# A change to a kernel

A Trainium2 kernel in raw Bass. Each change is traced through the code before it is run; then its result is given, and at the end why.

## The inputs

From the reference program:

~~~python
kernel_name = 'mk_flamingo_gated_d4_seqx_r8_c6f1cf'
~~~

The reference program's inputs, by name, type and shape:

~~~text
x: float32 [4, 256, 128]
ctx_1024: float32 [4, 256, 128]
mask_BxSxS2_bk0: bool [4, 256, 256]
g_xattn: float32 [4]
g_ffn: float32 [4]
L0_xattn_Wq: float32 [128, 128]
L0_xattn_Wk: float32 [128, 128]
L0_xattn_Wv: float32 [128, 128]
L0_xattn_Wo: float32 [128, 128]
L0_ffn_W_Q: float32 [128, 128]
L0_ffn_W_K: float32 [128, 128]
L0_ffn_W_O: float32 [128, 128]
L0_ffn_W_inv: float32 [128, 128]
L0_ffn_V_fwd: float32 [8, 128, 64]
L0_ffn_W_fwd: float32 [8, 128, 64]
L0_ffn_U_fwd: float32 [8, 128, 64]
L0_ffn_b_fwd: float32 [8, 128]
L0_ffn_V_inv: float32 [8, 128, 64]
L0_ffn_W_inv_exp: float32 [8, 128, 64]
L0_ffn_U_inv: float32 [8, 128, 64]
L0_ffn_b_inv: float32 [8, 128]
L0_ffn_router_w1: float32 [128, 128]
L0_ffn_router_b1: float32 [128]
L0_ffn_router_w2: float32 [8, 128]
L0_ffn_router_b2: float32 [8]
L0_ffn_alpha_bi: float32 []
L0_ffn_expert_bias: float32 [8]
L1_xattn_Wq: float32 [1024, 128]
L1_xattn_Wkv: float32 [2048, 128]
L1_xattn_Wo: float32 [128, 1024]
L1_xattn_nbias: float32 [1]
L1_ffn_centroids: float32 [8, 128]
L1_ffn_gamma: float32 [8, 128]
L1_ffn_beta: float32 [8, 128]
L1_ffn_W1: float32 [8, 512, 128]
L1_ffn_b1: float32 [8, 512]
L1_ffn_W2: float32 [8, 128, 512]
L1_ffn_b2: float32 [8, 128]
L2_ffn_kernel: float32 [128, 128]
L2_ffn_bias: float32 [128]
L2_ffn_a: float32 [128, 16]
L2_ffn_b: float32 [16, 128]
L3_xattn_ln_l_w: float32 [128]
L3_xattn_ln_l_b: float32 [128]
L3_xattn_ln_c_w: float32 [128]
L3_xattn_ln_c_b: float32 [128]
L3_xattn_Wq: float32 [128, 1024]
L3_xattn_Wkv: float32 [128, 2048]
L3_xattn_Wo: float32 [1024, 128]
L3_xattn_bo: float32 [128]
L3_ffn_gate_w: float32 [8, 128]
L3_ffn_gate_k: float32 [8, 128, 512]
L3_ffn_up_k: float32 [8, 128, 512]
L3_ffn_down_k: float32 [8, 512, 128]
L3_ffn_sh_gate: float32 [128, 256]
L3_ffn_sh_up: float32 [128, 256]
L3_ffn_sh_down: float32 [256, 128]
~~~

## The kernel

This version passes the check below. Parts that the changes do not touch are left out, as marked.

~~~python
from contextlib import ExitStack
import numpy as np
import concourse.bass as bass
from concourse import mybir
F32 = mybir.dt.float32
F32R = mybir.dt.float32r
U8 = mybir.dt.uint8
ALU = mybir.AluOpType
ACT = mybir.ActivationFunctionType
AX = mybir.AxisListType
P = 128
B, S, D = 4, 256, 128
T = B * S
NT = T // P
H = 16
HALF = 512
E = 8
BLK = 32
GH = P // BLK
NG = H // GH
DH8 = D // H
DH = 64
NQ = 4
# ... lines 24 to 43 left out
W_A = 2 * P
W_F0 = 4 * P
W_B = 4 * QW
W_F1 = 1024
W_F3 = 1536
W_SH = 768
NF = 4
class Order:
    def __init__(self, eng, sem):
        self.eng, self.sem = eng, sem
# ... lines 54 to 67 left out
    def wait(self):
        self.eng.wait_ge(self.sem, self.base if self.i is None else self.i * self.per + (self.base + self.local))
    def step(self, ins):
        self.done(ins)
        self.wait()
START = 4
class Signal:
    def __init__(self, sem, per, passes):
        self.sem, self.per, self.passes = sem, per, passes
    def at(self, call, i, k):
        return i * self.per + (call * self.per * self.passes + k + START)
def build(nc, x, ctx_tok, ctx_t, mask, small, wa0, wf0, wb1, wf1, wa2, wb3, wf3, out):
    stack = ExitStack()
    with stack:
        def sb(name, shape, dt=F32):
            return stack.enter_context(nc.sbuf_tensor(name, shape, dt))
        def sem(name):
            return stack.enter_context(nc.semaphore(name))
        sm = sb("small_operands", [P, N_SMALL])
        res = sb("residual", [P, NT, D])
        xn = sb("normed_tokens", [P, NT, D])
# ... lines 89 to 93 left out
        ch = sb("context_t_high", [P, T], F32R)
        cl = sb("context_t_low", [P, T], F32R)
# ... lines 96 to 107 left out
        raw_a = sb("raw_a", [P, E * W_F1])
        raw_b = sb("raw_b", [P, E * W_F3 + W_SH])
        RA0, RF0 = 0, NG * W_A
        RB3 = 0
        RB1, RA2, CAP = 0, NQ * W_B, NQ * W_B + NG * W_A
        cap = raw_b[:, CAP:CAP + B * 2 * S].rearrange("p (b k q) -> p b k q", b=B, k=2)
        NWF, NWR = 8192, 9472
        wf = sb("work", [P, NWF])
        wr = sb("work_split", [P, NWR], F32R)
        def col(name, a=0, n=None):
            at, width = SMALL[name]
            return sm[:, at + a:at + (width if n is None else a + n)]
        ident = col("ident")
        ps = stack.enter_context(nc.psum_tensor("banks", [P, 8, HALF], F32))
        def bank(i, n=1):
# ... lines 123 to 129 left out
        ld = {n: sem("loaded_" + n) for n in ("x", "x1", "ctx_t", "ctx_tok", "small", "rest", "mask", "a0", "f0", "b1", "f1", "a2", "b3", "f3")}
# ... lines 131 to 134 left out
        s_ctx = sem("context_split")
        s_ve = sem("ln_variance_ready")
        s_pow = sem("ln_power_ready")
        s_xn = sem("ln_tile_ready")
        s_xt = sem("ln_half_transposed")
        s_xf = sem("ln_half_copied")
        s_xs = sem("ln_half_split")
# ... lines 142 to 148 left out
        def signals(prefix, passes, **per):
            return {k: Signal(sem(f"{prefix}_{k}"), n, passes) for k, n in per.items()}
        def splits(m):
            return m - (m > 6)
        def norm_sums(dve, order, n, h, src):
# ... lines 154 to 164 left out
            nc.vector.tensor_scalar(z.ve[:, at], z.mv[:, at, 1], EPS, None, ALU.add).then_inc(s_ve, 1)
        def norm_tiles(dve, order, n, h, src, dst):
            z = Z[n == 5]
            at = slice(4 * h, 4 * h + 4)
            dve.wait_ge(s_ve, 2 * n + h + 1)
            dve.wait_ge(s_pow, 2 * n + h + 1)
            order.step(nc.vector.tensor_tensor(rt[:, :], z.rs[:, at], z.rs[:, at], ALU.mult))
            order.step(nc.vector.scalar_tensor_tensor(out=rt[:, :], in0=rt[:, :], scalar=-0.5, in1=z.ve[:, at],
                                                      op0=ALU.mult, op1=ALU.mult))
            order.step(nc.vector.scalar_tensor_tensor(out=z.rs[:, at], in0=rt[:, :], scalar=1.5, in1=z.rs[:, at],
                                                      op0=ALU.add, op1=ALU.mult))
            for t in range(4 * h, 4 * h + 4):
                nc.vector.tensor_scalar(dst[:, t, :], src[:, t, :], z.mv[:, t, 0:1], z.rs[:, t:t + 1],
                                        ALU.subtract, ALU.mult).then_inc(s_xn, 1)
        def norm_dve_tokens(dve, order, n, src, dst, meanwhile=None, tail=None, first=0):
            for h in range(first, 2):
# ... lines 181 to 197 stand in the diff
                    last = nc.tensor.transpose(ps[:, k + h, (t % 4) * P:(t % 4 + 1) * P], src[:, t, :], ident)
                last.then_inc(s_xt, 1)
        def norm_act(act, m, f32=True, high=None, w=None, b=None, k=6):
            for h in range(2):
                act.wait_ge(s_xt, 2 * m + h + 1)
                act.wait_ge(s_xs, 2 * splits(m))
                if f32 and w is None:
# ... lines 205 to 210 left out
        def norm_dve_split(dve, order, m, hi, lo, from_bank=True, k=6):
            for h in range(2):
                dve.wait_ge(s_xf, 2 * m + h + 1)
                src = bank(k + h) if from_bank else half(xf, h)
                if not from_bank:
                    order.step(nc.vector.tensor_copy(half(hi, h), src))
                nc.vector.tensor_tensor(half(lo, h), src, half(hi, h).bitcast(F32), ALU.subtract).then_inc(s_xs, 1)
# ... lines 218 to 231 left out
        def back_half(dve, order, r, n, h, signal=None):
            dve.wait_ge(s_rt, 2 * r + h + 1)
            t = res[:, 4 * h:4 * h + 4, :].rearrange("p t d -> p (t d)")
            ins = nc.vector.scalar_tensor_tensor(out=t, in0=bank(6 + h), scalar=gate[:, n:n + 1], in1=t,
                                                 op0=ALU.mult, op1=ALU.add)
            if signal is None:
                order.step(ins)
            else:
                ins.then_inc(signal, 1)
        A = signals("a", NG, w=2, q=4, hi=4, y=4, km=8, v=2, mx=16, red=16, m2=2, mt=2, yf=2, s=8, p=8, pv=8,
                    raw=2, rt=2, att=2)
# ... lines 243 to 265 left out
        def small_pe(pe, c, m):
            def at(i, name, k):
                pe.wait_ge(A[name].sem, A[name].at(c, i, k))
            def project(i, x, k):
# ... lines 270 to 273 left out
                src = (half(ch, h), half(cl, h)) if k else (half(xh, h), half(xl, h))
                mm3(bank(5), (a_wh[:, k * P:(k + 1) * P], a_wl[:, k * P:(k + 1) * P]), src).then_inc(A["q"].sem, 1)
# ... lines 276 to 356 left out
        def small_act(act, c):
            if c == 0:
                act.wait_ge(s_va, 1)
            else:
                act.wait_ge(ld["ctx_tok"], 16)
# ... lines 362 to 365 left out
            def high(i, x, k, used=True):
# ... lines 367 to 369 left out
                nc.scalar.activation(half(a_hi, k), bank(5), ACT.Copy).then_inc(A["hi"].sem, 1)
            def value_tiles(i, x):
                t = slice(4 * (x % 2), 4 * (x % 2) + 4)
                nc.scalar.activation(a_vg[:, t, :, 0:DH8],
                                     vsrc[:, t, bass.ds((i + x // 2) * BLK, BLK)].rearrange("p t (j d) -> p t j d", j=GH),
                                     ACT.Copy).then_inc(A["v"].sem, 1)
            def slot(i, x, asking, projecting, maxing):
# ... lines 377 to 385 left out
                nc.scalar.activation(half(a_raw, x % 2), bank(4), ACT.Copy).then_inc(A["raw"].sem, 1)
# ... lines 387 to 403 left out
        def small_weights(dve, c, i, raw, r0, loaded=None):
# ... lines 405 to 410 left out
        def small_dve(dve, order, c, raw, r0, before_last=None):
            def at(i, name, k):
                dve.wait_ge(A[name].sem, A[name].at(c, i, k))
            def stack(i, x, k):
                at(i, "hi", 2 * x + k + 1)
                nc.vector.scalar_tensor_tensor(out=half((a_y, a_ky)[k], x % 2), in0=half(a_hi, k).bitcast(F32),
                                               scalar=col(("lo_q", "lo_k")[k]), in1=bank(5),
                                               op0=ALU.mult, op1=ALU.add).then_inc(A["y"].sem, 1)
            def masked_keys(i, x, heads=range(GH)):
                at(i, "y", 2 * x + 2)
                for j in heads:
                    nc.vector.tensor_scalar(half(a_km[j], x % 2), half(a_ky, x % 2).bitcast(F32), col("one_rows"),
                                            col("head", j, 1), ALU.add, ALU.mult).then_inc(A["km"].sem, 1)
# ... lines 424 to 501 left out
        def small_out_act(act):
            for h in range(2):
                act.wait_ge(s_ot, h + 1)
                nc.scalar.activation(half(a_att_t, h), bank(h), ACT.Copy).then_inc(s_oc, 1)
        class Count:
            def __init__(self, name, total):
                self.sem, self.total = sem("w_" + name), total
            def wait(self, eng, c, n):
                if n > 0:
                    eng.wait_ge(self.sem, c * self.total + n)
        NG8 = 8 * NQ
        LAST = NQ - 1
        W = {n: Count(n, t) for n, t in dict(
            w=2 * NQ, qk=NG8, eh=NG8, el=NG8, vp=4 * NQ, va=4 * NQ, s=NG8, y=NG8, p=NG8, ps=NG8, pv=NG8, pvc=4 * NQ,
# ... lines 516 to 522 stand in the diff
        w_side = [t[:, a:a + 4096] for t, a in ((raw_b, 8192), (raw_a, 4096))]
        w_rb = [s[:, 0:2048] for s in w_side]
        w_rows = nc.dram_tensor("reciprocal_rows", (2 * 8, S), F32, kind="Internal").ap()
        w_pv = [[[t[:, a + 512 * k:a + 512 * (k + 1)] for k in range(4)] for t, a in ((wf, 6144), (s, 2048))]
# ... lines 527 to 538 left out
        def wide_pe(pe, c, m, raw, r0):
            def at(name, n):
                W[name].wait(pe, c, n)
            def project(x):
# ... lines 543 to 545 left out
                for n in range(2):
                    w = [t[:, n * QW + p * P:n * QW + (p + 1) * P] for t in w_w[i % 2]]
                    src = (half(ch, h), half(cl, h)) if n else (half(xh, h), half(xl, h))
                    mm3(bank(6 + n), w, src).then_inc(W["qk"].sem, 1)
# ... lines 550 to 607 left out
            def body(i):
                ahead = i < LAST
                for g in range(8):
                    x = 4 * i + g // 2
                    values(8 * i + g)
                    if g < 6 or ahead:
                        scores(8 * i + g + 2)
                    if g == 0:
                        at("va", 4 * i + 4)
                    if g % 2 == 0 and (g < 4 or ahead):
                        if g == 6:
                            at("va", 4 * i + 6)
                        project(x + 2)
                    if g % 2 == 1:
                        denominators(x)
                    if g == 5 and ahead:
                        at("el", 2 * (x + 2) + 2)
# ... lines 625 to 630 stand in the diff
                        output(i - 1, 0)
                    if g == 6 and not ahead:
                        output(i - 1, 1)
                if ahead:
                    if i:
                        output(i - 1, 1)
                    else:
                        at("el", 2 * (4 * i + 5) + 2)
                    for h in range(2):
                        at("acc", 2 * (i - 1) + h + 1)
# ... lines 641 to 655 stand in the diff
            def at(name, n):
                W[name].wait(act, c, n)
            def high(x):
# ... lines 659 to 661 left out
                nc.scalar.activation(half(w_q[0], h), bank(6), ACT.Copy).then_inc(W["eh"].sem, 1)
                at("qk", 2 * x + 2)
                nc.scalar.activation(half(w_k[0], h), bank(7), ACT.Copy).then_inc(W["eh"].sem, 1)
            def sums(x):
                at("pv", 2 * x + 2)
                at("o", 2 * (x // 4 - 2) + x % 2 + 1)
                nc.scalar.activation(w_pv[c][x // 4 % 2][x % 4], bank(4), ACT.Copy).then_inc(W["pvc"].sem, 1)
            def value_tiles(n, k):
# ... lines 670 to 673 left out
                nc.scalar.activation(w_v[:, 2 * m:2 * m + 2, :].rearrange("p t c -> p (t c)"),
                                     bank(k), ACT.Copy).then_inc(W["va"].sem, 1)
# ... lines 676 to 679 left out
            def body(i):
                ahead = i < LAST
                for g in range(8):
                    x = 4 * i + g // 2
                    if g % 2:
                        sums(x)
                    elif g < 4 or ahead:
                        high(x + 2)
                    if g < 6 or ahead:
                        weights(8 * i + g + 2)
                    if ahead and g == 5:
                        value_tiles(4 * i + 4, 6)
                        value_tiles(4 * i + 5, 7)
                if ahead:
                    value_tiles(4 * i + 6, 6)
                    value_tiles(4 * i + 7, 7)
# ... lines 696 to 703 left out
        def wide_pool(pool, c):
            def add(g):
# ... lines 706 to 708 left out
                nc.gpsimd.tensor_tensor(w_ps[g % 2].rearrange("p (h q) -> p h q", h=2), v[:, :, 0, :],
                                        v[:, :, 1, :], ALU.add).then_inc(W["ps"].sem, 1)
# ... lines 711 to 731 left out
        def wide_weights(dve, c, i, raw, r0, loaded=None):
            if loaded is not None:
                dve.wait_ge(loaded, 16)
            wide_weights_high(dve, c, i, raw, r0)
            wide_weights_low(dve, c, i, raw, r0)
        def wide_weights_high(dve, c, i, raw, r0):
            qkv = raw[:, i * W_B + r0:i * W_B + r0 + 3 * QW]
            W["qk"].wait(dve, c, 8 * (i - 1))
            nc.vector.tensor_copy(w_w[i % 2][0], qkv).then_inc(W["w"].sem, 1)
        def wide_weights_low(dve, c, i, raw, r0):
# ... lines 742 to 748 stand in the diff
                h = x % 2
# ... lines 750 to 783 left out
            def add(i, h):
                at("o", 2 * i + h + 1)
                at("acc", 2 * i + h)
                r = xn[:, 4 * h:4 * h + 4, :].rearrange("p t d -> p (t d)")
                nc.vector.tensor_tensor(r, r, bank(6 + h), ALU.add).then_inc(W["acc"].sem, 1)
            def body(i):
                ahead = i < LAST
                for g in range(8):
# ... lines 792 to 797 stand in the diff
                        wide_weights_high(dve, c, i + 1, raw, r0)
                    if g == 3 and ahead:
                        wide_weights_low(dve, c, i + 1, raw, r0)
                    if ahead:
                        if g == 7:
                            reciprocal(i)
                            if i:
                                add(i - 1, 0)
                                add(i - 1, 1)
                    else:
                        if g % 2 == 0 and g:
                            normalise(g // 2 - 1)
                        if g == 4:
# ... lines 811 to 816 stand in the diff
                    add(i, 0)
                    normalise(3)
                    between()
# ... lines 820 to 825 stand in the diff
                body(i)
        def tokens_in(dve, order, n, src, halves=(0, 1)):
            for h in halves:
                r = res[:, 4 * h:4 * h + 4, :].rearrange("p t d -> p (t d)")
                s = src[:, 4 * h:4 * h + 4, :].rearrange("p t d -> p (t d)")
                order.done(nc.vector.scalar_tensor_tensor(out=r, in0=s, scalar=gate[:, n:n + 1], in1=r,
                                                          op0=ALU.mult, op1=ALU.add))
# ... lines 833 to 842 left out
        def split_stack(order, w, at, last=False):
# ... lines 844 to 859 left out
        stk = stk_t[:, :, :]
        s_lg, s_lx, s_le, s_st, s_sk, s_wt = [sem(n) for n in (
# ... lines 862 to 869 left out
        def softmax_act(act, n, scale=1.0, src=lg, dst=ex):
            act.wait_ge(s_lx, n + 1)
            nc.scalar.activation(dst, src, ACT.Exp, scale=scale).then_inc(s_le, 1)
        def logits_pe(src, w, k, at=0, ready=None):
            for t in range(NT):
                if ready is not None and t % 4 == 0:
# ... lines 876 to 889 stand in the diff
        f_c = (wr[:, 4096:5120], wr[:, 5120:6144])
        f_wt = wr[:, 6144:7168]
        f_vw = [(wr[:, 640 * b:640 * b + 256], wr[:, 640 * b + 256:640 * b + 512]) for b in range(4)]
        f_sel = [wr[:, 640 * b + 512:640 * b + 640] for b in range(4)]
        f_cum = wf[:, 0:1024]
        f_xs = [wf[:, 1024 + 512 * k:1536 + 512 * k] for k in range(2)]
        f_z = [wf[:, 2048 + 512 * k:2560 + 512 * k] for k in range(2)]
# ... lines 897 to 905 left out
        def f0_compose_pe(pe):
            for k, n in enumerate(("W_Q", "W_K")):
                nc.tensor.matmul(ps[:, 5, k * P:(k + 1) * P], col("W_inv"), col(n), start=True, stop=True)
            nc.tensor.matmul(ps[:, 5, 2 * P:3 * P], col("W_Q"), col("router_w1"), start=True, stop=True).then_inc(s_fm, 1)
            pe.wait_ge(ld["f0"], 16)
# ... lines 911 to 914 left out
            nc.tensor.matmul(ps[:, 5, 0:P], f_inv[0], col("router_w1"), start=True, stop=True).then_inc(s_fm, 1)
# ... lines 916 to 918 left out
        def f0_compose_act(act):
            act.wait_ge(s_fm, 1)
            nc.scalar.activation(wf[:, 6464:6848], ps[:, 5, 0:3 * P], ACT.Copy).then_inc(s_fd, 1)
            for k in range(2):
                act.wait_ge(s_fm, 2 + k)
                nc.scalar.activation(f_raw[:, :, 0, k * P:(k + 1) * P], bank(k).rearrange("p (k c) -> p k c", k=NKT),
                                     ACT.Copy).then_inc(s_fd, 1)
            act.wait_ge(s_fm, 4)
            nc.scalar.activation(f_r[1], ps[:, 5, 0:P], ACT.Copy).then_inc(s_fd, 1)
            for k in range(2):
                act.wait_ge(s_fm, 5 + k)
                nc.scalar.activation(f_raw[:, :, 1, k * P:(k + 1) * P], bank(2 + k).rearrange("p (k c) -> p k c", k=NKT),
                                     ACT.Copy).then_inc(s_fd, 1)
        def f0_pe(pe, m):
# ... lines 933 to 963 left out
            def body(i, ahead):
                for n in range(4):
                    out(i, n)
                    if n < 2 or ahead:
                        products(i, n + 2)
                        routed(i, n + 2)
# ... lines 970 to 974 left out
            pe.wait_ge(s_wt, 1)
# ... lines 976 to 982 left out
        def f0_act(act):
            for br in range(2):
                act.wait_ge(s_fp, br + 1)
                nc.scalar.activation(f_h[br], bank(2 * br, 2), ACT.Gelu, bias=col("rb1")).then_inc(s_fh, 1)
            softmax_act(act, 0, src=lg2, dst=ex2)
            stack_act(act, 0, f_wt)
            for i in range(NKT):
                for n in range(4):
# ... lines 991 to 993 left out
                    nc.scalar.activation(f_xs[n % 2], bank(n % 2), ACT.Copy).then_inc(F["xs"].sem, 1)
            act.wait_ge(s_fb, 1)
            nc.scalar.activation(half(out_t, 0), bank(6), ACT.Copy).then_inc(s_fo, 1)
# ... lines 997 to 1006 left out
        def f0_dve(dve, order):
# ... lines 1008 to 1032 left out
            def body(i, ahead):
                for n in range(4):
                    if n < 2 or ahead:
                        weigh(i, n + 2)
                    if n < 2 and ahead:
                        weights(i + 1, n)
# ... lines 1039 to 1051 left out
            order.step(nc.vector.tensor_tensor(rcol2, rcol2, col("inv_n"), ALU.mult))
            order.step(nc.vector.tensor_tensor(ex2, ex2, across(rcol2), ALU.mult))
            hi, lo = [stk.rearrange("p t (b x e) -> p x b t e", b=2, x=2)[:, x] for x in range(2)]
            both = ex2.rearrange("p (b t) e -> p b t e", b=2)
            order.step(nc.vector.tensor_copy(hi.bitcast(F32R), both))
            nc.vector.tensor_tensor(lo.bitcast(F32R), both, hi, ALU.subtract).then_inc(s_st, 1)
# ... lines 1058 to 1067 stand in the diff
        g_sel = [wr[:, 9216 + 128 * k:9344 + 128 * k] for k in range(2)]
# ... lines 1069 to 1086 stand in the diff
        def f1_pe(pe, m):
            logits_pe(xf, col("centroids"), 5, ready=2 * m + 1)
            def up(i, n):
                s, h, f = n // 8, n // 4 % 2, n % 4
                if n % 8 == 0:
                    pe.wait_ge(G["w"].sem, G["w"].at(0, i, 5 * s + 5))
# ... lines 1093 to 1099 stand in the diff
                    s, h, f = n // 8, n // 4 % 2, n % 4
                    at("al", n + 1)
                    if f == 0:
                        at("t", 2 * s + h - 1)
                    last = mm3(bank(3 + h), [v[:, 512 + f * P:512 + (f + 1) * P] for v in g_w[s]], g_a[n % 4],
                               start=f == 0, stop=f == NF - 1)
                    last.then_inc(G["dn"].sem, 1)
# ... lines 1107 to 1115 stand in the diff
                    down(n)
# ... lines 1117 to 1130 stand in the diff
                    s, f = n // 8, n % 4
# ... lines 1132 to 1137 stand in the diff
                    if n % 8 == 4:
# ... lines 1139 to 1145 stand in the diff
                    h = n % 2
                    pool.wait_ge(G["t"].sem, G["t"].at(0, i, n + 1))
                    pool.wait_ge(G["acc"].sem, G["acc"].at(0, i, n - 1))
                    nc.gpsimd.tensor_tensor(half(out_t, h), half(out_t, h), g_t[h], ALU.add).then_inc(G["acc"].sem, 1)
            passes(pool, body)
        def f1_piece(dve, i, s, k):
            def expert(base, n):
                return sm[:, bass.ds(i * (2 * n) + (s * n + SMALL[base][0]), n)]
            w1 = raw_a[:, bass.ds(i * (2 * W_F1) + s * W_F1, 512)]
            w2 = raw_a[:, bass.ds(i * (2 * W_F1) + (s * W_F1 + 512), 512)]
            (hi, lo), gam = g_w[s], expert("gamma", 1)
            if k == 0:
                ins = nc.vector.tensor_scalar(hi[:, 0:512], w1, gam, None, ALU.mult)
            elif k == 1:
                ins = nc.vector.tensor_copy(hi[:, 512:1024], w2)
            elif k == 2:
                dve.wait_ge(G["w"].sem, G["w"].at(0, i, 5 * s + 1))
                ins = nc.vector.scalar_tensor_tensor(out=lo[:, 0:512], in0=w1, scalar=gam,
                                                     in1=hi[:, 0:512].bitcast(F32), op0=ALU.mult, op1=ALU.subtract)
            elif k == 3:
# ... lines 1166 to 1182 stand in the diff
            pick_max(order, oh, lg, t1, mcol)
            nc.vector.tensor_copy(lg, mcol.unsqueeze(2).to_broadcast((P, NT, E))).then_inc(s_lx, 1)
            dve.wait_ge(s_le, 2)
            order.step(nc.vector.tensor_scalar(ex, ex, 1.0, None, ALU.add))
# ... lines 1187 to 1190 left out
            def step(i, n, last_pass=False):
                def at(name, k):
                    dve.wait_ge(G[name].sem, G[name].at(0, i, k))
                s = n // 8
                at("a", n + 1)
                at("dn", n - 3)
                nc.vector.tensor_tensor(g_a[n % 4][1], g_af[n % 4], g_a[n % 4][0].bitcast(F32), ALU.subtract)\
                    .then_inc(G["al"].sem, 1)
                if n % 4 == 1 and n > 1:
                    weigh(dve, i, (n - 5) // 4)
                for k in () if s == 1 and last_pass or n >= 16 else {2: (0, 1), 3: (2,), 4: (3, 4)}.get(n % 8, ()):
                    if k == 0:
                        at("dn", 8 * s)
                        at("cb", s)
                    if s == 0:
                        f1_piece(dve, i, 1, k)
                    else:
                        f1_piece(dve, i + 1, 0, k)
            def body(i, last_pass):
                for n in range(2, 16 if last_pass else 18):
                    step(i, n, last_pass)
                if last_pass:
                    weigh(dve, i, 3)
            def weigh(dve, i, q):
# ... lines 1215 to 1219 left out
                nc.vector.scalar_tensor_tensor(out=g_t[h], in0=bank(3 + h), scalar=b2, in1=half(g_cw, h),
                                               op0=ALU.add, op1=ALU.mult).then_inc(G["t"].sem, 1)
# ... lines 1222 to 1227 left out
        def quant_pool(pool):
            pool.wait_ge(s_qm, 1)
            nc.gpsimd.partition_all_reduce(q_s[1][:, :], q_s[0][:, :], P, bass.bass_isa.ReduceOp.max).then_inc(s_qa, 1)
        def quant_pe(pe):
            nc.tensor.matmul(ps[:, 4, 0:D], col("lora_a"), col("lora_b"), start=True, stop=True).then_inc(s_ql, 1)
        def quant_dve_max(dve):
            nc.vector.tensor_reduce(q_s[0][:, :], col("quant_w"), AX.X, ALU.max, apply_absolute_value=True).then_inc(s_qm, 1)
        def quant_dve(dve, order):
# ... lines 1236 to 1244 left out
            nc.vector.tensor_tensor(w, w, ps[:, 4, 0:D], ALU.add).then_inc(s_qw, 1)
# ... lines 1246 to 1249 left out
        k_wt = wr[:, 8192:9216]
# ... lines 1251 to 1257 left out
        def f3_pe(pe, m):
            logits_pe(xf, col("gate_w"), 5, ready=2 * m + 1)
            pe.wait_ge(s_xs, 2 * splits(m) + 2)
            def up(i, n, shared=False):
                s, h, f, nf = (SHARED if shared else FULL)[n % 16]
                if h == 0 and f == 0:
                    if shared:
# ... lines 1265 to 1267 left out
                pe.wait_ge(K["a"].sem, K["a"].at(0, i, n - 1))
                for k in range(2):
# ... lines 1270 to 1276 stand in the diff
                def down(n):
                    s, h, f, nf = steps[n]
                    at("al", n + 1)
                    if f == 0:
                        at("t", 2 * s + h - 1)
                    c0 = (2 * nf + f) * P
                    mm3(bank(4 + h), [v[:, c0:c0 + P] for v in k_w[s]], k_a[n % 2], start=f == 0, stop=f == nf - 1)\
                        .then_inc(K["dn"].sem, 1)
# ... lines 1285 to 1309 stand in the diff
                at(i, "gu", n + 1)
                at(i, "a", n - 1)
                nc.scalar.activation(k_sg[n % 2], bank(n % 2), ACT.Silu).then_inc(K["sg"].sem, 1)
            def high(i, n):
# ... lines 1314 to 1323 stand in the diff
                        at(i, "t", 2 * s)
                        nc.scalar.activation(k_cw, bank(6, 2), ACT.Copy).then_inc(K["cc"].sem, 1)
# ... lines 1326 to 1332 stand in the diff
                    h = n % 2
                    pool.wait_ge(K["t"].sem, K["t"].at(0, i, n + 1))
                    pool.wait_ge(K["acc"].sem, K["acc"].at(0, i, n - 1))
                    nc.gpsimd.tensor_tensor(half(out_t, h), half(out_t, h), k_t[h], ALU.add).then_inc(K["acc"].sem, 1)
            with pool.Fori(0, PASSES) as i:
                body(i, 4)
            body(PASSES, 2)
        def f3_piece(dve, i, s, k):
# ... lines 1341 to 1347 left out
                ins = nc.vector.tensor_tensor(lo[:, c], w[:, c], hi[:, c].bitcast(F32), ALU.subtract)
# ... lines 1349 to 1357 stand in the diff
            order.step(nc.vector.tensor_copy(lg, ps[:, 5, 0:NT * E].rearrange("p (t e) -> p t e", t=NT)))
            softmax_dve(dve, order, 2)
            pick_max(order, oh, ex, t1, mcol)
            order.step(nc.vector.scalar_tensor_tensor(out=lg.rearrange("p t e -> p (t e)"), in0=oh.rearrange("p t e -> p (t e)"),
                                                      scalar=-2.0, in1=ex.rearrange("p t e -> p (t e)"),
                                                      op0=ALU.mult, op1=ALU.add))
# ... lines 1364 to 1402 left out
            def step(i, n, last_pass=False):
                at(i, "sg", n + 1)
                at(i, "al", n - 1)
                at(i, "ah", n - 1)
                nc.vector.tensor_tensor(k_af[n % 2], k_sg[n % 2], bank(2 + n % 2), ALU.mult).then_inc(K["a"].sem, 1)
                if n >= 1:
                    low(i, n - 1)
                if n % 4 == 2 and n > 2:
                    weigh(i, (n - 6) // 4)
                if n == 19:
                    weigh(i, 4)
                if n < 16:
                    for k in {3: (0, 1), 4: (2,), 5: (3, 4)}.get(n % 8, ()):
                        next_weights(i, n // 8, k, last_pass)
            def body(i, last_pass):
                for n in range(3, 20 if last_pass else 19):
                    step(i, n, last_pass)
                if last_pass:
                    low(i, 19)
                    weigh(i, 5)
# ... lines 1423 to 1425 left out
        def split_ctx(dve, order):
            dve.wait_ge(ld["ctx_t"], 16)
            order.step(nc.vector.tensor_copy(ch[:, :], out_t[:, :]))
            nc.vector.tensor_tensor(cl[:, :], out_t[:, :], ch[:, :].bitcast(F32), ALU.subtract).then_inc(s_ctx, 1)
        def mask_cap(dve, order):
            dve.wait_ge(ld["mask"], 16)
# ... lines 1432 to 1436 left out
        def start(eng, *uses):
            for use, names in uses:
                for name in names.split():
                    eng.sem_inc(use[name].sem, START)
        @block.sync
        def _(sp):
            def load(dst, src, name):
                sp.dma_start(dst, src).then_inc(ld[name], 16)
# ... lines 1445 to 1459 left out
            sp.wait_ge(G["w"].sem, G["w"].at(0, PASSES, 0))
# ... lines 1461 to 1465 left out
            for h in range(2):
                sp.wait_ge(s_res, h + 1)
                sp.dma_start(out[:, 4 * h:4 * h + 4, :], res[:, 4 * h:4 * h + 4, :]).then_inc(s_out, 16)
            sp.wait_ge(s_out, 32)
        @block.gpsimd
        def _(pool):
# ... lines 1472 to 1495 left out
        def _(act):
            start(act, (A, "hi v p raw"), (F, "xs"), (G, "a cc"), (K, "sg ah cc"))
            act.wait_ge(ld["small"], 16)
            nc.scalar.activation(gate[:, :], col("gates"), ACT.Tanh).then_inc(s_gate, 1)
            norm_act(act, 0, f32=False, high=xh)
            act.wait_ge(s_vp, 1)
            nc.scalar.activation(a_vall, bank(0, 2), ACT.Copy).then_inc(s_va, 1)
            small_act(act, 0)
            act.wait_ge(ld["rest"], 16)
# ... lines 1505 to 1521 left out
        def _(dve):
# ... lines 1523 to 1525 left out
            norm_dve_tokens(dve, order, 0, res, xn, None, lambda h: dve.wait_ge(ld[("x", "x1")[h]], 16))
# ... lines 1527 to 1529 left out
            dve.wait_ge(ld["rest"], 16)
            quant_dve_max(dve)
            dve.wait_ge(s_gate, 1)
            small_dve(dve, order, 0, raw_a, RA0, lambda: (f0_scales(dve, order), mask_cap(dve, order)))
            quant_dve(dve, order)
# ... lines 1535 to 1542 stand in the diff
                W["acc"].wait(dve, c, 2 * LAST + h + 1)
                tokens_in(dve, order, n, xn, (h,))
# ... lines 1545 to 1554 stand in the diff
                            lambda h: back_half(dve, order, 2, 3, h))
            norm_dve_split(dve, order, 4, xh, xl)
            def context_and_first():
# ... lines 1558 to 1560 left out
                tokens_in(dve, order, 4, a_att, (0,))
# ... lines 1562 to 1572 stand in the diff
                order.step(nc.vector.tensor_tensor(r, bank(6 + h).rearrange("p (t d) -> p t d", t=4),
                                                   col("quant_bias").unsqueeze(1).to_broadcast((P, 4, D)), ALU.add))
                tokens_in(dve, order, 5, xn, (h,))
# ... lines 1576 to 1582 stand in the diff
            for h in range(2):
# ... lines 1584 to 1591 stand in the diff
                back_half(dve, order, 4, 7, h, s_res)
        @block.tensor
        def _(pe):
            start(pe, (A, "q mx mt s pv rt"), (F, "x yw u"), (G, "up dn cb"), (K, "gu dn cb"))
            pe.wait_ge(ld["small"], 16)
            norm_pe(pe, 0, 0)
            pe.wait_ge(ld["ctx_t"], 16)
# ... lines 1599 to 1605 left out
            pe.wait_ge(ld["rest"], 16)
# ... lines 1607 to 1610 left out
            f0_pe(pe, 1)
# ... lines 1612 to 1618 stand in the diff
            small_pe(pe, 1, 4)
# ... lines 1620 to 1653 left out
def layout(v):
# ... lines 1655 to 1706 left out
    for br, (nv, nw, nu) in enumerate((("V_fwd", "W_fwd", "U_fwd"), ("W_inv_exp", "V_inv", "U_inv"))):
        for k in range(NKT):
# ... lines 1709 to 1712 left out
            expert = 2 * k + r[None, :] // 64
# ... lines 1714 to 1750 left out
~~~

## The check

Each version is built for the chip and then run in the instruction-level simulator with its race detector on. The run must end, and the outputs must be finite and agree with the reference within bounds. A version can fail by a data race, a semaphore race, a deadlock, NaN or inf, wrong values, a read of memory that it has not written, or a refusal by the build. The simulator fills memory that was never written with NaN and refuses most reads of bytes that still belong to an earlier tile. The race detector takes semaphore waits and drains, with what follows from them, as order. Queue order serves between TensorE's matmuls and transposes, except in the row-tile case below; on another engine it does not order a compute instruction's write after an earlier compute instruction's read, whatever the distance. It also counts as data races, when nothing orders them, two engines on one PSUM bank and 32-partition quadrant, reads included; two matmuls from different row tiles of one tiling mode into one bank and quadrant; and two Pool instructions in which different Q7 cores both read or both write the same 16 partitions, the cores being counted from each operand's start partition. A wait on an engine's compute instruction covers its earlier compute instructions. Most reads of SBUF or PSUM bytes last written under another tensor's name are refused, padding included.

## Change 1, to the kernel above

~~~diff
--- before.py
+++ after.py
@@ -181,17 +181,25 @@
                 if tail is not None:
                     tail(h)
                 norm_sums(dve, order, n, h, src)
+            for h in range(2):
+                norm_tiles(dve, order, n, h, src, dst)
             if meanwhile is not None:
                 meanwhile()
-            for h in range(2):
-                norm_tiles(dve, order, n, h, src, dst)
         def norm_pool(pool, n):
             z = Z[n == 5]
             for h in range(2):
                 at = slice(4 * h, 4 * h + 4)
                 pool.wait_ge(s_ve, 2 * n + h + 1)
                 nc.gpsimd.tensor_tensor(z.rs[:, at], z.ve[:, at], mhalf[:, :], ALU.pow).then_inc(s_pow, 1)
+        def stream(n, k=1):
+            for _ in range(n):
+                nc.tensor.matmul(ps[:, k, 0:P], ident, ident, start=True, stop=True)
         def norm_pe(pe, n, m, src=xn, k=6):
+            if n in (3, 4, 9):
+                stream(6)
+                for h in range(2):
+                    pe.wait_ge(s_ve, 2 * n + h + 1)
+                    stream(6)
             for h in range(2):
                 for t in range(4 * h, 4 * h + 4):
                     pe.wait_ge(s_xn, NT * n + t + 1)
@@ -516,7 +524,7 @@
             dn=4 * NQ, rec=LAST + 4, row=16 * LAST, rb=32 * LAST, sp=4, nm=4 * LAST, at=4, o=2 * NQ, acc=2 * NQ).items()}
         w_q = (wr[:, 0:1024], wr[:, 1024:2048])
         w_k = (wr[:, 2048:3072], wr[:, 3072:4096])
-        w_w = [(wr[:, a:a + 768], wr[:, a + 768:a + 1536]) for a in (6144, 4096)]
+        w_w = [(wr[:, a:a + 768], wr[:, a + 768:a + 1536]) for a in (7680, 4096)]
         w_v = wf[:, 0:2048].rearrange("p (t c) -> p t c", t=NT)
         w_p = [wf[:, 2048 + 1024 * k:3072 + 1024 * k] for k in range(3)]
         w_ps = [wf[:, 5120 + 512 * k:5632 + 512 * k] for k in range(2)]
@@ -625,6 +633,8 @@
                         wide_values(i + 1, 0, 6)
                         wide_values(i + 1, 1, 7)
                     if not ahead and g in (2, 4, 6):
+                        if c == 0 and g == 6:
+                            f1_shifts_pe(pe, range(4, 6), 0)
                         spread(g // 2 - 1)
                     if g == (7 if ahead else 4) and i:
                         at("el", 2 * (x + 2 if ahead else x + 1) + 2)
@@ -641,15 +651,21 @@
                         wide_values(i + 1, 2 + h, 6 + h)
                 else:
                     output(i, 0)
+                    if c == 0:
+                        f1_shifts_pe(pe, range(6, 8), 0)
                     spread(3)
                     output(i, 1)
             for h in range(2):
                 pe.wait_ge(s_xs, 2 * splits(m) + h + 1)
                 project(h)
+                if c == 0:
+                    f1_shifts_pe(pe, range(2 * h, 2 * h + 2), 4)
             at("va", 2)
             scores(0)
             at("va", 4)
             scores(1)
+            if c == 0:
+                pe.wait_ge(s_gd, 1)
             for i in range(NQ):
                 body(i)
         def wide_act(act, c, func, bias):
@@ -742,7 +758,7 @@
             qkv = raw[:, i * W_B + r0:i * W_B + r0 + 3 * QW]
             W["w"].wait(dve, c, 2 * i + 1)
             nc.vector.tensor_tensor(w_w[i % 2][1], qkv, w_w[i % 2][0].bitcast(F32), ALU.subtract).then_inc(W["w"].sem, 1)
-        def wide_dve(dve, order, c, raw, r0, between):
+        def wide_dve(dve, order, c, raw, r0, between, spare):
             def at(name, n):
                 W[name].wait(dve, c, n)
             def low(x):
@@ -792,6 +808,8 @@
                     x = 4 * i + g // 2
                     if g < 6 or ahead:
                         bound(8 * i + g + 2)
+                    if g == 5 and not ahead:
+                        spare(0)
                     if g % 2 == 0 and (g < 4 or ahead):
                         low(x + 2)
                     if g == 1 and ahead:
@@ -811,6 +829,7 @@
                             add(i - 1, 0)
                         if g == 6:
                             add(i - 1, 1)
+                            spare(1)
                         if g % 2 == 1:
                             reciprocal(LAST + g // 2)
                 if not ahead:
@@ -820,6 +839,8 @@
                     add(i, 1)
             low(0)
             low(1)
+            if c == 0:
+                f1_shifts_dve(dve, 0)
             bound(0)
             bound(1)
             for i in range(NQ):
@@ -876,14 +897,14 @@
                     nc.tensor.wait_ge(s_xf, ready + t // 4)
                 last = nc.tensor.matmul(ps[:, k, (at + t) * E:(at + t + 1) * E], src[:, t * P:(t + 1) * P], w, start=True, stop=True)
             last.then_inc(s_lg, 1)
-        def stack_pe(pe, n):
+        def stack_pe(pe, n, k=6):
             pe.wait_ge(s_st, n + 1)
             for t in range(NT):
-                last = nc.tensor.transpose(ps[0:BLK, 6 + t // 4, (t % 4) * P:(t % 4 + 1) * P], stk[:, t, :], ident)
+                last = nc.tensor.transpose(ps[0:BLK, k + t // 4, (t % 4) * P:(t % 4 + 1) * P], stk[:, t, :], ident)
             last.then_inc(s_sk, 1)
-        def stack_act(act, n, wt):
+        def stack_act(act, n, wt, k=6):
             act.wait_ge(s_sk, n + 1)
-            nc.scalar.activation(wt[0:BLK, :], ps[0:BLK, 6:8, :].rearrange("p a b -> p (a b)"), ACT.Copy).then_inc(s_wt, 1)
+            nc.scalar.activation(wt[0:BLK, :], ps[0:BLK, k:k + 2, :].rearrange("p a b -> p (a b)"), ACT.Copy).then_inc(s_wt, 1)
         F = signals("f0", NKT, w=6, x=4, yw=4, xs=4, z=4, u=4)
         s_fm, s_fd, s_fp, s_fh, s_fc, s_fb, s_fo, s_fq = [sem("f0_" + n) for n in (
             "weights_product", "weights_copied", "router_product", "router_hidden", "sums_split", "bias", "first_half", "second_half")]
@@ -1058,10 +1079,11 @@
             weigh(0, 0)
             weigh(0, 1)
             f0_passes(dve, body)
+            wide_weights(dve, 0, 0, raw_b, RB1, ld["b1"])
             dve.wait_ge(s_fb, 2)
             nc.vector.tensor_copy(half(out_t, 1), bank(7)).then_inc(s_fq, 1)
         G = signals("f1", E // 2, w=10, up=16, a=16, al=16, dn=16, cb=2, cc=2, t=4, acc=4)
-        s_gb = sem("f1_bias_product")
+        s_gb, s_gd = sem("f1_bias_product"), sem("f1_bias_shifted")
         g_w = [(wr[:, 2048 * s:2048 * s + 1024], wr[:, 2048 * s + 1024:2048 * s + 2048]) for s in range(2)]
         g_a = [(wr[:, 4096 + 1024 * k:4608 + 1024 * k], wr[:, 4608 + 1024 * k:5120 + 1024 * k]) for k in range(4)]
         g_wt = wr[:, 8192:9216]
@@ -1069,18 +1091,19 @@
         g_af = [wf[:, 4096 + 512 * k:4608 + 512 * k] for k in range(4)]
         g_cw = wf[:, 1024:2048]
         g_t = [wf[:, 2048 + 512 * k:2560 + 512 * k] for k in range(2)]
-        g_shift = wf[:, 3072:3072 + E * NF]
         g_b1 = [wf[:, 3104 + NF * k:3104 + NF * (k + 1)] for k in range(2)]
         PASSES = E // 2
-        def passes(eng, body):
-            with eng.Fori(0, PASSES - 1) as i:
+        def passes(eng, body, stacked=None):
+            if stacked is not None:
+                body(0, False, stacked)
+            with eng.Fori(0 if stacked is None else 1, PASSES - 1) as i:
                 body(i, False)
             body(PASSES - 1, True)
-        def f1_shifts_pe(pe):
+        def f1_shifts_pe(pe, experts, k):
             pe.wait_ge(ld["f1"], 16)
-            for e in range(E):
+            for e in experts:
                 for f in range(NF):
-                    last = nc.tensor.matmul(ps[:, 4, e * NF + f:e * NF + f + 1],
+                    last = nc.tensor.matmul(ps[:, k, e * NF + f:e * NF + f + 1],
                                             raw_a[:, e * W_F1 + f * P:e * W_F1 + (f + 1) * P], col("beta", e, 1),
                                             start=True, stop=True)
             last.then_inc(s_gb, 1)
@@ -1093,7 +1116,7 @@
                 pe.wait_ge(G["a"].sem, G["a"].at(0, i, max(0, n - 2)))
                 mm3(ps[:, (0, 1, 2, 7)[n % 4], :], [v[:, f * P:(f + 1) * P] for v in g_w[s % 2]],
                     (half(xh, h), half(xl, h))).then_inc(G["up"].sem, 1)
-            def body(i, last_pass):
+            def body(i, last_pass, stacked=None):
                 def at(name, k):
                     pe.wait_ge(G[name].sem, G[name].at(0, i, k))
                 def down(n):
@@ -1107,9 +1130,12 @@
                 for n in range(16):
                     if n + 2 < 16 or not last_pass:
                         up(i, n + 2)
+                    if n == 0 and stacked is not None:
+                        stacked()
                     if n % 8 == 2:
                         s = n // 8
                         at("cc", s)
+                        pe.wait_ge(s_wt, 2)
                         for h in range(2):
                             last = nc.tensor.matmul(bank(5 + h), g_sel[s], half(g_wt, h), start=True, stop=True)
                         last.then_inc(G["cb"].sem, 1)
@@ -1117,14 +1143,11 @@
             pe.wait_ge(s_xs, 2 * splits(m) + 2)
             up(0, 0)
             up(0, 1)
-            stack_pe(pe, 1)
-            pe.wait_ge(s_wt, 2)
-            passes(pe, body)
+            passes(pe, body, lambda: stack_pe(pe, 1, 5))
             back_pe(pe, G["acc"], 0)
         def f1_act(act):
             softmax_act(act, 1, scale=-1.0)
-            stack_act(act, 1, g_wt)
-            def body(i, last_pass):
+            def body(i, last_pass, stacked=None):
                 def at(name, k):
                     act.wait_ge(G[name].sem, G[name].at(0, i, k))
                 for n in range(16):
@@ -1132,6 +1155,8 @@
                     at("up", n + 1)
                     at("al", n - 3)
                     at("dn", n - 3)
+                    if n == 2 and stacked is not None:
+                        stacked()
                     b, hidden = g_b1[s][:, f:f + 1], bank((0, 1, 2, 7)[n % 4])
                     nc.scalar.activation(g_af[n % 4], hidden, ACT.Relu, bias=b).then_inc(s_act, 1)
                     nc.scalar.activation(g_a[n % 4][0], hidden, ACT.Relu, bias=b).then_inc(G["a"].sem, 1)
@@ -1139,7 +1164,7 @@
                         at("cb", s + 1)
                         at("t", 2 * s)
                         nc.scalar.activation(g_cw, bank(5, 2), ACT.Copy).then_inc(G["cc"].sem, 1)
-            passes(act, body)
+            passes(act, body, lambda: stack_act(act, 1, g_wt, 5))
         def f1_pool(pool):
             def body(i, last_pass):
                 for n in range(4):
@@ -1166,17 +1191,18 @@
                 dve.wait_ge(G["w"].sem, G["w"].at(0, i, 5 * s + 2))
                 ins = nc.vector.tensor_tensor(lo[:, 512:1024], w2, hi[:, 512:1024].bitcast(F32), ALU.subtract)
             else:
-                nc.vector.tensor_tensor(g_b1[s], g_shift[:, bass.ds(i * (2 * NF) + s * NF, NF)], expert("b1", NF), ALU.add)
+                nc.vector.tensor_copy(g_b1[s], expert("b1", NF))
                 ins = nc.vector.tensor_copy(g_sel[s], expert("sel_e", P))
             ins.then_inc(G["w"].sem, 1)
-        def f1_first(dve):
+        def f1_first(dve, part):
             dve.wait_ge(ld["f1"], 16)
-            for k in range(4):
+            for k in (range(2), range(2, 4))[part]:
                 f1_piece(dve, 0, 0, k)
-        def f1_shifts_dve(dve, order):
-            dve.wait_ge(s_gb, 1)
-            order.step(nc.vector.tensor_copy(g_shift, ps[:, 4, 0:E * NF]))
-            f1_piece(dve, 0, 0, 4)
+        def f1_shifts_dve(dve, part):
+            dve.wait_ge(s_gb, 2 * part + 2)
+            n = E * NF // 2
+            b1 = col("b1", part * n, n)
+            nc.vector.tensor_tensor(b1, b1, ps[:, (4, 0)[part], part * n:(part + 1) * n], ALU.add).then_inc(s_gd, 1)
         def f1_dve(dve, order):
             dve.wait_ge(s_lg, 3)
             order.step(nc.vector.tensor_copy(lg, ps[:, 5, 0:NT * E].rearrange("p (t e) -> p t e", t=NT)))
@@ -1270,7 +1296,7 @@
                     c0 = (k * nf + f) * P
                     last = mm3(bank(2 * k + n % 2), [v[:, c0:c0 + P] for v in k_w[s]], (half(xh, h), half(xl, h)))
                 last.then_inc(K["gu"].sem, 1)
-            def body(i, last_pass, shared):
+            def body(i, last_pass, shared, stacked=False):
                 steps = SHARED if shared else FULL
                 def at(name, k):
                     pe.wait_ge(K[name].sem, K[name].at(0, i, k))
@@ -1285,25 +1311,26 @@
                 for n in range(len(steps)):
                     if n + 2 < len(steps) or not shared:
                         up(i, n + 2, shared or (last_pass and n + 2 >= 16))
+                    if n == 0 and stacked:
+                        stack_pe(pe, 2)
                     if n % 8 == 3 and not shared:
                         s = n // 8
                         at("cc", s)
+                        pe.wait_ge(s_wt, 3)
                         for h in range(2):
                             last = nc.tensor.matmul(bank(6 + h), k_sel[s], half(k_wt, h), start=True, stop=True)
                         last.then_inc(K["cb"].sem, 1)
                     down(n)
             up(0, 0)
             up(0, 1)
-            stack_pe(pe, 2)
-            pe.wait_ge(s_wt, 3)
-            with pe.Fori(0, PASSES - 1) as i:
+            body(0, False, False, True)
+            with pe.Fori(1, PASSES - 1) as i:
                 body(i, False, False)
             body(PASSES - 1, True, False)
             body(PASSES, True, True)
             back_pe(pe, K["acc"], 2)
         def f3_act(act):
             softmax_act(act, 2)
-            stack_act(act, 2, k_wt)
             def at(i, name, k):
                 act.wait_ge(K[name].sem, K[name].at(0, i, k))
             def gates(i, n):
@@ -1314,10 +1341,12 @@
                 at(i, "a", n + 1)
                 at(i, "dn", n - 1)
                 nc.scalar.activation(k_a[n % 2][0], k_af[n % 2], ACT.Copy).then_inc(K["ah"].sem, 1)
-            def body(i, last_pass):
+            def body(i, last_pass, stacked=None):
                 for n in range(1, 20 if last_pass else 17):
                     gates(i, n)
                     high(i, n - 1)
+                    if n == 1 and stacked is not None:
+                        stacked()
                     if n % 8 == 5:
                         s = n // 8
                         at(i, "cb", s + 1)
@@ -1326,7 +1355,7 @@
                 if last_pass:
                     high(i, 19)
             gates(0, 0)
-            passes(act, body)
+            passes(act, body, lambda: stack_act(act, 2, k_wt))
         def f3_pool(pool):
             def body(i, count):
                 for n in range(count):
@@ -1349,9 +1378,9 @@
             else:
                 ins = nc.vector.tensor_copy(k_sel[s], sm[:, bass.ds(i * (2 * P) + (s * P + SMALL["sel_e"][0]), P)])
             ins.then_inc(K["w"].sem, 1)
-        def f3_first(dve):
+        def f3_first(dve, part):
             dve.wait_ge(ld["f3"], 16)
-            for k in range(5):
+            for k in (range(2), range(2, 5))[part]:
                 f3_piece(dve, 0, 0, k)
         def f3_dve(dve, order):
             dve.wait_ge(s_lg, 4)
@@ -1535,8 +1564,7 @@
             norm_dve_tokens(dve, order, 1, res, xn, None, lambda h: back_half(dve, order, 0, 0, h))
             norm_dve_split(dve, order, 1, xh, xl)
             f0_dve(dve, order)
-            norm_dve_tokens(dve, order, 2, res, xn, lambda: wide_weights(dve, 0, 0, raw_b, RB1, ld["b1"]),
-                            lambda h: back_half(dve, order, 1, 1, h))
+            norm_dve_tokens(dve, order, 2, res, xn, None, lambda h: back_half(dve, order, 1, 1, h))
             norm_dve_split(dve, order, 2, xh, xl, k=4)
             order.step(nc.vector.memset(xn[:, :, :], 0.0))
             def wide_half(c, n, h):
@@ -1545,10 +1573,11 @@
             def wide_first(c, n, k):
                 wide_half(c, n, 0)
                 norm_sums(dve, order, k, 0, res)
-            wide_dve(dve, order, 0, raw_b, RB1, lambda: wide_first(0, 2, 3))
-            norm_dve_tokens(dve, order, 3, res, xn, lambda: f1_first(dve), lambda h: wide_half(0, 2, h), 1)
+            wide_dve(dve, order, 0, raw_b, RB1, lambda: (f1_shifts_dve(dve, 1), wide_first(0, 2, 3)), lambda k: f1_first(dve, k))
+            norm_dve_tokens(dve, order, 3, res, xn, None, lambda h: wide_half(0, 2, h), 1)
             norm_dve_split(dve, order, 3, xh, xl)
-            f1_shifts_dve(dve, order)
+            dve.wait_ge(s_gd, 2)
+            f1_piece(dve, 0, 0, 4)
             f1_dve(dve, order)
             tokens_in(dve, order, 3, xn)
             norm_dve_tokens(dve, order, 4, res, xn, lambda: small_weights(dve, 1, 0, raw_b, RA2, ld["a2"]),
@@ -1562,11 +1591,14 @@
                 norm_sums(dve, order, 6, 0, res)
                 for h in range(2):
                     norm_tiles(dve, order, 5, h, ctok, ctok)
+            def context_split():
+                norm_dve_split(dve, order, 5, ch, cl, False)
+                wide_weights(dve, 1, 0, raw_a, RB3, ld["b3"])
             def last_att(h):
                 dve.wait_ge(A["att"].sem, A["att"].at(1, NG, 0))
                 tokens_in(dve, order, 4, a_att, (h,))
             small_dve(dve, order, 1, raw_b, RA2, context_and_first)
-            norm_dve_tokens(dve, order, 6, res, xn, lambda: norm_dve_split(dve, order, 5, ch, cl, False), last_att, 1)
+            norm_dve_tokens(dve, order, 6, res, xn, context_split, last_att, 1)
             def quantised(h):
                 dve.wait_ge(s_rt, 2 * 3 + h + 1)
                 r = xn[:, 4 * h:4 * h + 4, :]
@@ -1576,7 +1608,6 @@
             for h in range(2):
                 quantised(h)
                 norm_sums(dve, order, 7, h, res)
-            wide_weights(dve, 1, 0, raw_a, RB3, ld["b3"])
             for h in range(2):
                 norm_tiles(dve, order, 7, h, res, xn)
                 norm_sums(dve, order, 8, h, xn)
@@ -1584,8 +1615,8 @@
                 norm_tiles(dve, order, 8, h, xn, xn)
             norm_dve_split(dve, order, 7, xh, xl, False)
             order.step(nc.vector.tensor_copy(xn[:, :, :], col("bo").unsqueeze(1).to_broadcast((P, NT, D))))
-            wide_dve(dve, order, 1, raw_a, RB3, lambda: wide_first(1, 6, 9))
-            norm_dve_tokens(dve, order, 9, res, xn, lambda: f3_first(dve), lambda h: wide_half(1, 6, h), 1)
+            wide_dve(dve, order, 1, raw_a, RB3, lambda: wide_first(1, 6, 9), lambda k: f3_first(dve, k))
+            norm_dve_tokens(dve, order, 9, res, xn, None, lambda h: wide_half(1, 6, h), 1)
             norm_dve_split(dve, order, 8, xh, xl)
             f3_dve(dve, order)
             for h in range(2):
@@ -1612,7 +1643,6 @@
             wide_first_values_pe(pe, 0)
             norm_pe(pe, 2, 2, k=4)
             wide_pe(pe, 0, 2, raw_b, RB1)
-            f1_shifts_pe(pe)
             norm_pe(pe, 3, 3)
             f1_pe(pe, 3)
             norm_pe(pe, 4, 4)
~~~

### Trace

1. Hunks in order.
 - `norm_dve_tokens`: `norm_tiles` before `meanwhile()`.
 - `stream`, `norm_pe`: dummy matmuls into bank 1, columns 0:128, for n = 3, 4, 9, with `s_ve` waits.
 - `w_w[0]`: wr 6144 moves to 7680 (7680:8448 and 8448:9216).
 - `wide_pe`: shift matmuls into bank 0 (experts 4 to 7) and bank 4 (experts 0 to 3); wait on `s_gd`.
 - `wide_dve`: `spare(0)`, `spare(1)`, `f1_shifts_dve(dve, 0)`.
 - `stack_pe`/`stack_act`: bank parameter k.
 - `f0_dve`: `wide_weights` for c = 0 moved in.
 - f1: `s_gd` added, `g_shift` dropped, `passes` peels pass 0, stack moved to banks 5 and 6; shifts added into `b1` in `sm`.
 - f3: stack inside pass 0, first pieces split in two.
 - Main programs: calls moved to match, `context_split` added.

2. Norm reorder. Does a removed wait leave `xn` open? For norm 6, `norm_dve_split(5)` used to come first and waited `s_xf` 11 and 12. The previous TensorE reader of `xn` was `norm_pe(4)`, already covered by split 4, which waits on half copies made after its transposes. `norm_tiles` still waits `s_ve` and `s_pow` 13, 14. `norm_act` for m=6 waits `s_xs` 12, met by split 5, whose inputs need only the norm 5 tiles, issued inside `context_and_first`. No cycle forms.

3. Stream into bank 1. Could another engine be reading bank 1? For n=4, ACT reads of bank 1 (n=13 last) precede `al`, and the last `down` waits `at("al", 16)`; that closes it. For n=3 and 9 the predecessor is `wide_pe`; the score banks are in lines left out, but `values(31)` waits the last weights, so the score readers should have finished. `back_half` reads 6 and 7. The streams write with `start=True`, and nothing reads them. The `s_ve` waits come before the `s_xn` waits that already depended on them.

4. `w_w[0]` space. 9216 is within NWR 9472, and `w_w[1]` is 4096:5632, `w_q`/`w_k` 0:4096. During f0 the printed users of wr are below 2560, 4096:6144 and `f_wt` 6144:7168; the old place overlapped `f_wt`, the new one does not. Other f0 and wide names (897-905, 527-538) are left out. `g_wt` 8192:9216 and `g_a[3]` 7168:8192 overlap, but f1 lies between the two wide calls, after all of c=0's projections. For c=1 the write now precedes `quantised`; the buffers that product reads are left out. The last attention wait `A["att"].at(1, NG, 0)` stands ahead of it.

5. Early shifts, bank 4. `project(h)` follows `s_xs` 5 or 6; at h=0 that is split m=2 half 0, which read bank 4 after the ACT copy signalled `s_xf`. So bank 4 is free when experts 0, 1 arrive. Two calls give `s_gb` = 2. DVE `low(0)`, `low(1)`, then waits `s_gb` 2 and reads columns 0:16 (4 experts of 4). TensorE issues bodies, hence bank 4 values, only after `s_gd` 1. `project(1)` needs at most `low(0)`, issued earlier, so there is no cycle. `ld["f1"]` must arrive; its issuing waits are left out, though raw_a's f0 weights are spent by then.

6. Late shifts, bank 0. At g=6 of the last body, `values(30)` is issued first; scores stop at g=5 (index 31). If even groups hold banks 0 and 1, `values(30)` waits for the weights made from bank 0. The bank assignment is in left-out lines. The calls bring `s_gb` to 3, then 4, both before `spread(3)`. DVE runs `normalise(3)`, then waits 4 and reads bank 0 columns 16:32, matching `part * n` with n=16 and experts 4 to 7. The next bank 0 write is `up(0,0)`, which waits `G["w"]` 5, whose `f1_piece(..., 4)` follows `dve.wait_ge(s_gd, 2)`. Order holds.

7. `b1` in place: who writes before the read? `small` data is loaded and rest waited on; the add gives `b1 + shift` at e*4+f, the same indexing as `expert("b1", NF)`. The self-wait on `s_gd` 2 supplies the read-after-write order that the Trainium skill (VectorE: DVE Perf Modes) says queue order alone does not give. One PSUM input and one SBUF input is legal.

8. `spare(0)` writes wr 0:1024, which is `w_q[0]`. Are scores still reading it? It follows `bound(31)` at g=5. `bound` is left out, but it handles score group 31, so a wait on `s` 32 is the natural content, and TensorE matmuls complete in order. No later score exists. `spare(1)` writes wr 1024:2048 for f1; piece 2 waits `G["w"]` 1. For c=1, f3 pieces take the same places in time; their `ld["f3"]` load is left out and could only hurt if it waited on something after `spare`. raw_a 0:8192 is not c=0's side buffer, which is raw_b 8192:12288.

9. f1 stack. First trip: TensorE up 0, 1, then n=0: up 2 (waits a 0), `stack_pe` into 5, 6 after `s_st` 2. Bank 5's logits were copied by DVE before `s_st`; bank 6 was freed by `s_xs`. ACT does n=0, 1, then at n=2 waits up 3 and `s_sk` 2, copies, `s_wt` 2. TensorE n=1: up 3 into bank 7, which the stack no longer uses. n=2: up 4 waits a 2, after the copy; then `s_wt` 2 precedes the selector matmul into 5, 6. DVE's steps follow its `s_st` increment and need only a 1, a 2. Passes 1, 2 run in `Fori(1, 3)`, and 3 last; `at` uses i, so counts continue.

10. f3 stack. TensorE up 0, 1, 2; up 2 waits a 1, from DVE step 0, after `s_st` 3 and ACT `gates(0, 0)`. ACT: gates 1, high 0 (a 1), then `stack_act` on `s_sk` 3. DVE step 1 needs sg 2, and low 0 needs ah 1, both already issued. Down 0 follows al 1; n=3 waits `s_wt` 3. Banks 6, 7 are untouched by ups (0 to 3) and downs (4, 5). The chain drains.

11. Does ACT now overwrite routing data early? `g_af[0:2]` is wf 4096:5120, written before the stack is read; `stk` is a view of `stk_t`, and the place of `lg`, `ex` is left out. No printed line shows an overlap.

12. Weighing. Every printed chain closes. The riskiest new access is the `spare(0)` write over `w_q[0]`, resting on `bound(31)` issued before it; next is bank 0 in the last wide body, resting on `values(30)`, and the moved `w_w[0]`. Remaining risk is a data race in left-out buffers or banks, possible but unshown. The forecast is a pass.

Verdict before the run: it passes the check (chance of passing: 75 in 100).

### Result

The version failed with a data race.

~~~text
PsumBankConflict: PSUM bank conflict (core 0): PE WRITE(banks) and the earlier Activation READ(banks) both use PSUM bank 6, partitions 0-31, and nothing orders them: the earlier instruction is Activation instruction #408 and engine PE is only synchronized with Activation instructions through #407.
Prior Instruction I-1525 : ACT Activation wait:S[ln_half_split]>=10 out=[dt.float32@normed_t_set:[[1024, 128], [1, 512]]] in=[dt.float32@banks_set+3072:[[4096, 128], [1, 512]], dt.float32@small_operands_set+917:[[3374, 128], [1, 1]], dt.float32@small_operands_set+916:[[3374, 128], [1, 1]], 0] func=ActivationFunctionType.Identity  update:S[ln_half_copied]++1
Current Instruction I-8119 :  PE Matmult wait:S[ln_tile_ready]>=49 out=[dt.float32@banks_set+3072:[[4096, 128], [1, 128]]] in=[dt.float32@small_operands_set:[[3374, 128], [1, 128]], dt.float32@normed_tokens_set:[[1024, 128], [1, 128]]] start_tensor_calc=True stop_tensor_calc=True is_transpose=True tile_size=(128, 128) tile_position=(0, 0) 
~~~

## Trying a fix

The transpose waits `s_xn` 49 = 8*6 + 0 + 1, so it is norm 6, tile 0, writing bank 6 (3072 / 512). The Activation instruction waits `s_xs` 10 = 2 * splits(5) and raises `s_xf`: it is the m=5 read of bank 6, making the count 11. Before the change, `norm_dve_split(dve, order, 5, ch, cl, False)` waited `s_xf` 11 and 12 ahead of the norm 6 tiles, and so ordered TensorE too. Moving `norm_tiles` before `meanwhile()` removed that; step 2 checked `xn` and not the banks. Bank 7 has the same gap. TensorE needs `s_xf` 12 before these transposes. A wait in `norm_pe` supplies it and keeps the new DVE order. The other printed `meanwhile` calls show no such `s_xf` wait.

~~~diff
--- before.py
+++ after.py
@@ -196,4 +196,6 @@
                 nc.tensor.matmul(ps[:, k, 0:P], ident, ident, start=True, stop=True)
         def norm_pe(pe, n, m, src=xn, k=6):
+            if n == 6:
+                pe.wait_ge(s_xf, 2 * m)
             if n in (3, 4, 9):
                 stream(6)
~~~

With m = 6, likely in the left-out call, the wait asks for 12 and so covers both m=5 reads. Those need only the norm 5 transposes, queued earlier, and split 4. The old version had the same dependence by way of DVE, so no new cycle should form. No memory is added. The first failure may hide another in the second wide phase, norm 9 or f3, where moved writes meet left-out buffers. A pass is likely. Chance of passing: 85 in 100.

The patched version passed the check.

The pass confirms that the missing order was the cause, and also the inferred m = 6: 10 would miss the reads, and 14 would wait on norm 6's own transposes. It does not speak for a chip, where the patched version was not run. This is a cure that keeps the new DVE order. It gives up one overlap: 12 also holds bank 6's transposes, for which 11 would do; `2 * m + h - 1` per half would restore it.

## Why change 1 failed

The Trainium skill (PSUM) asks for a semaphore between two engines on one bank and quadrant. Before the change TensorE inherited that order through DVE, whose split stood ahead of the tiles; `norm_pe` itself never waited for an emptied bank. On a chip, overlap raises `PSUM_COLLISION` and spoils reads, and an early transpose could replace norm 5's data. A chip would be exposed; the failing version was not run there.

The trace in hindsight. Step 2 quoted the very waits at stake, "`norm_dve_split(5)` used to come first and waited `s_xf` 11 and 12", yet asked only whether `xn` stayed open and whether a cycle formed. "No cycle forms" closed the step.

The printed defaults point to the gap: `norm_pe(pe, n, m, src=xn, k=6)` and `norm_act(..., k=6)` share banks 6 and 7. The calls for norms 5 and 6 and the reads in `norm_act` are left out; the message shows bank 6 for both engines, and bank 7 is inferred. Listing what the first `s_xn` count of norm 6 implied before and after would have exposed the lost order.

Step 3 checked bank 1 for the new streams, for n = 4, 3 and 9, and did not return to norm 6. Step 12's "Every printed chain closes" does not hold for the reuse of bank 6, and its "Remaining risk is a data race in left-out buffers or banks" is false, since the lost wait stood in printed lines; the risks it ranked (`spare(0)`, bank 0, `w_w[0]`) are not what the run reported, and the patched version passed with all three in place.

Step 9 also has a slip that did no harm: "up 4 waits a 2, after the copy". ACT's a 2 comes from its n=1, and `stacked()` runs at n=2, before a 3, so a 2 does not cover the copy; the `pe.wait_ge(s_wt, 2)` before the selector matmul does.

To carry over. When a call containing a semaphore wait moves behind instructions that signal another engine, list every buffer and PSUM bank whose reuse that signal guarded through the wait, not only the tensor the moved lines name.
